# A change to a kernel

A Trainium2 kernel in Tile. Each change is traced through the code before it is run; then its result is given, and at the end why.

## The inputs

From the reference program:

~~~python
kernel_name = 'mk_xattn_ffn_d1_seqx_r4_fa3e8d'
~~~

The reference program's inputs, by name, type and shape:

~~~text
x: float32 [8, 256, 512]
fside_S2_0: float32 [256]
ctx_2048: float32 [8, 256, 512]
L0_xattn_k: float32 [32, 512]
L0_ffn_gate_w: float32 [8, 512]
L0_ffn_shared_wg: float32 [704, 512]
L0_ffn_shared_wu: float32 [704, 512]
L0_ffn_shared_wd: float32 [512, 704]
L0_ffn_exp_wg: float32 [8, 352, 512]
L0_ffn_exp_wu: float32 [8, 352, 512]
L0_ffn_exp_wd: float32 [8, 512, 352]
~~~

## The kernel

This version passes the check below.

~~~python
from contextlib import ExitStack
import concourse.bass as bass
import concourse.tile as tile
from concourse import mybir
from concourse.masks import make_identity
from concourse._compat import with_exitstack
F32 = mybir.dt.float32
I32 = mybir.dt.int32
AF = mybir.ActivationFunctionType
ALU = mybir.AluOpType
AX = mybir.AxisListType
PE = mybir.EngineType.PE
P = 128
B, D, L = 8, 256, 512
NH = 8
H = D // NH
NT = 16
R = D // NT
NTOK = NT * P
NLB = L // P
NCHUNK = 4
TPC = NT // NCHUNK
TC = TPC * P
NEXP = 8
FF = 352
F_TILES = [(0, 128), (128, 128), (256, 96)]
SFF = 2 * FF
NSF = 6
LAST = SFF % P
NGU = 2 * NLB * FF
NWD = len(F_TILES) * L
Q = 32
NQ = P // Q
HALVES = 2 * NTOK // P
CPE = NTOK // P
SQUARES = (7, 8, 9, 11, 12, 13, 14)
NPURE, NMIX, NCOND = 26, NEXP, 16
NSURE, NHALF = NPURE + NMIX, NMIX + NCOND
NBLK = NPURE + NHALF
HP = P // 2
SIN, SOUT = (0, 0, 1, 1), (0, 1, 1, 0)
BIN, BOUT = (1, 3, 0, 2), (0, 2, 1, 3)
STRAIGHT, TURNED = (6, 7, 4, 5, 3, 2, 5, 4), (2, 3)
TZ = [(d, d - 1) for d in STRAIGHT] + [(d - 1, d) for d in TURNED] + [(1, 0), (0, 1)]
NTZ = len(TZ) * HP
TZ_AT = {(0, 3): 0, (1, 3): 2, (0, 1): 4, (1, 2): 4, (0, 2): 6, (2, 3): 8}
TZ_10, TZ_01 = 10, 11
H9 = 10
EPS = 1e-5
CTXBUFS, TZBUFS = 5, 3
WARM, FILL = 5, 3
SCALE = 2.5
@with_exitstack
def tile_xattn_moe(
    ctx: ExitStack,
    tc: tile.TileContext,
    x: bass.AP,
    xv: bass.AP,
    cT: bass.AP,
    toep: bass.AP,
    skip: bass.AP,
    gwT: bass.AP,
    sgu: bass.AP,
    sd: bass.AP,
    egu: bass.AP,
    ed: bass.AP,
    out: bass.AP,
):
    nc = tc.nc
    V, G, A, T, S = nc.vector, nc.gpsimd, nc.scalar, nc.tensor, nc.sync
    ctx.enter_context(tc.manual_schedule())
    PS = bass.MemoryType.PSUM
    def pool(name, bufs=1, stack=ctx, **kw):
        return stack.enter_context(tc.tile_pool(name=name, bufs=bufs, **kw))
    shared_scope, conv_scope, ps_scope = ExitStack(), ExitStack(), ExitStack()
    const = pool("const")
    small = pool("small", 2)
    dram = pool("dram", space=bass.MemoryType.DRAM)
    rows = pool("rows", 4)
    shp = pool("shp", stack=shared_scope)
    cvp = pool("cvp", 3, stack=conv_scope, side="right")
    ps_acc = pool("ps_acc", 3, stack=ps_scope, space=PS)
    ps_tp = pool("ps_tp", 2, stack=ps_scope, space=PS)
    x1, x2, ctxT, tzs = {}, {}, {}, {}
    def load_tile(t):
        if t < NT:
            x1[t] = cvp.tile([P, L], F32, tag="x1", name=f"x1_{t}")
            S.dma_start(out=x1[t], in_=xv[t])
            ctxT[t] = cvp.tile([P, NLB + 2, B, R], F32, tag="ctx", name=f"ctxT_{t}", bufs=CTXBUFS)
            S.dma_start(out=ctxT[t], in_=cT[t])
    def load_residual(t):
        if 0 <= t < NT:
            x2[t] = shp.tile([P, L], F32, tag="x2", name=f"x2_{t}", bufs=9)
            S.dma_start(out=x2[t], in_=x[t])
    def load_toeplitz(h):
        if h < H:
            tzs[h] = cvp.tile([P, NTZ], F32, tag="tz", name=f"tz_{h}", bufs=TZBUFS)
            S.dma_start(out=tzs[h], in_=toep[h])
    load_tile(0)
    load_toeplitz(0)
    load_tile(1)
    load_toeplitz(1)
    ones = const.tile([P, P], F32, name="ones")
    G.memset(ones, 1.0)
    A.activation(const.tile([P, 1], F32, name="table_first"), ones[:, :1], AF.Sqrt)
    filler = rows.tile([P, 2 * P], F32, tag="xg", name="filler")
    G.memset(filler, 0.0)
    ident = const.tile([P, P], F32, name="ident")
    make_identity(nc, ident)
    skip_sb = const.tile([P, D], F32, name="skip_sb")
    S.dma_start(out=skip_sb, in_=skip.partition_broadcast(P))
    gw_sb = const.tile([P, NLB, 32], F32, name="gw_sb")
    G.memset(gw_sb, 0.0)
    S.dma_start(out=gw_sb[:, :, :NEXP], in_=gwT.rearrange("(k p) e -> p k e", p=P))
    load_tile(2)
    rank = const.tile([P, NEXP], F32, name="rank")
    base = const.tile([P, NEXP], F32, name="base")
    for e in range(NEXP):
        G.memset(rank[:, e : e + 1], float(NEXP - e))
        G.memset(base[:, e : e + 1], float(NTOK * e))
    upper = const.tile([P, P], F32, name="upper")
    G.memset(upper, 1.0)
    G.affine_select(
        out=upper,
        in_=upper,
        pattern=[[1, P]],
        compare_op=ALU.is_gt,
        fill=0.0,
        base=0,
        channel_multiplier=-1,
    )
    def iota(name, n, step, mult, base=0, dtype=F32):
        t = const.tile([P, n], dtype, name=name)
        G.iota(
            t,
            pattern=[[step, n]],
            base=base,
            channel_multiplier=mult,
            allow_small_or_imprecise_dtypes=True,
        )
        return t
    tokoff = iota("tokoff", NT, P, 1, base=-NTOK)
    lane = iota("lane", 1, 0, 1)
    place = const.tile([P, NEXP], F32, name="place")
    G.tensor_copy(place, base)
    xn_d = dram.tile([NTOK + P, L], F32, name="xn_d")
    xv_d = [dram.tile([P, L], F32, name=f"xv_d{t}") for t in range(NT)]
    cv_d = {t: dram.tile([P, L], F32, name=f"cv_d{t}") for t in SQUARES}
    NCOL = NEXP * CPE
    table = dram.tile([P * NCOL, 2], F32, name="table")
    zero = rows.tile([P, L], F32, tag="xg", name="zero")
    G.memset(zero, 0.0)
    S.dma_start(out=table.rearrange("(p c) f -> p (c f)", p=P), in_=zero[:, : 2 * NCOL])
    S.dma_start(out=xn_d[NTOK:, :], in_=zero)
    S.dma_start(out=out[NTOK:, :], in_=zero)
    entries = const.tile([P, NCHUNK, TPC, 2, 2], F32, name="entries")
    masks = []
    for n in range(2):
        G.tensor_copy(
            entries[:, :, :, n, 0], tokoff.rearrange("p (c i) -> p c i", c=NCHUNK)
        )
        masks.append(const.tile([P, 2 * TPC + 1, NEXP], F32, name=f"mask{n}"))
        G.memset(masks[n], 0.0)
    wsh = shp.tile([P, NLB, 2 * SFF], F32, name="wsh")
    wshd = shp.tile([P, NSF, L], F32, name="wshd")
    def load_shared():
        S.dma_start(out=wsh, in_=sgu)
        S.dma_start(
            out=wshd[:, : NSF - 1], in_=sd[: (NSF - 1) * P].rearrange("(t p) d -> p t d", p=P)
        )
        for half in range(2):
            S.dma_start(
                out=wshd[half * LAST : (half + 1) * LAST, NSF - 1], in_=sd[(NSF - 1) * P :]
            )
    def stats(mv, n, src):
        st = small.tile([P, V.BN_STATS_DIM], F32, tag="st", name=f"st{n}")
        V.bn_stats(st, src)
        V.bn_aggr(mv, st)
    eps = const.tile([P, 1], F32, name="eps")
    G.memset(eps, EPS)
    def root(n, var, scale):
        r = small.tile([P, 1], F32, tag="rstd", name=f"rstd{n}", bufs=3)
        A.activation(r, var, AF.Sqrt, scale=scale, bias=eps)
        return r
    def sums_of(src, scratch, n):
        mean = small.tile([P, 1], F32, tag="mean", name=f"mean{n}")
        var = small.tile([P, 1], F32, tag="var", name=f"var{n}")
        A.activation(scratch, src, AF.Identity, accum_out=mean)
        A.mul(mean, mean, -1.0 / L)
        A.activation(scratch, src, AF.Square, bias=mean, accum_out=var)
        return mean, var
    def bias_of(n, mean, r):
        nb = small.tile([P, 1], F32, tag="nb", name=f"nb{n}", bufs=3)
        A.mul(nb, mean, r)
        return r, nb
    def rstd_of(mv, n):
        r = root(n, mv[:, 1:2], 1.0)
        V.reciprocal(r, r)
        nb = small.tile([P, 1], F32, tag="nb", name=f"nb{n}", bufs=3)
        V.scalar_tensor_tensor(nb, mv[:, 0:1], -1.0, r, ALU.mult, ALU.mult)
        return r, nb
    def normed(xn, src, rb):
        A.activation(xn, src, AF.Identity, scale=rb[0], bias=rb[1])
    def transposed(dst, src, n):
        pt = ps_tp.tile([P, NLB, P], F32, tag="tp", name=f"pt{n}")
        for k in range(NLB):
            T.transpose(pt[:, k, :], src[:, k * P : (k + 1) * P], ident)
        A.copy(dst, pt)
    vT, convT, xfT, xn1, xn2 = {}, {}, {}, {}, {}
    def make_first_vT():
        vT[0] = cvp.tile([P, NLB, B, R], F32, tag="vT", name="vT_0")
        xn = xn1.pop(0)
        pt = ps_tp.tile([P, NLB, P], F32, tag="tp", name="ptv_0")
        for mb in range(NLB):
            k = BIN.index(mb)
            T.transpose(pt[:, k, :], xn[:, k * P : (k + 1) * P], ident)
        first = BIN.index(0)
        for at in slice(first, first + 1), slice(0, first), slice(first + 1, NLB):
            A.copy(vT[0][:, at].rearrange("p k b r -> p k (b r)"), pt[:, at])
    def make_vT(t):
        vT[t] = cvp.tile([P, NLB, B, R], F32, tag="vT", name=f"vT_{t}")
        transposed(vT[t].rearrange("p k b r -> p k (b r)"), xn1.pop(t), f"v_{t}")
    xq = {}
    def quarters(key, rows_d):
        xq[key] = cvp.tile([P, NQ, P], F32, tag="xq", name=f"xq_{key[0]}{key[1]}", bufs=3)
        for q in range(NQ):
            S.dma_start(
                out=xq[key][q * Q : (q + 1) * Q],
                in_=rows_d[:, q * P : (q + 1) * P].rearrange("(c b) m -> b c m", b=Q),
            )
    def squares_T(dst, key):
        V.transpose(
            dst.rearrange("p k (c b) -> p c k b", b=Q),
            xq.pop(key).rearrange("p c (k a) -> p c k a", a=Q),
        )
    ahead = {}
    def first_sums(t):
        if t >= NT:
            return
        xn1[t] = cvp.tile([P, NQ, NLB, Q], F32, tag="xn1", name=f"xn1_{t}", bufs=2)
        ahead[t] = sums_of(x1[t], xn1[t].rearrange("p s k a -> p (s k a)"), f"1_{t}")
    def first_root(t):
        mean, var = ahead[t]
        ahead[t] = mean, root(f"1_{t}", var, 1.0 / L)
    def first_norm(t):
        mean, r = ahead.pop(t)
        V.reciprocal(r, r)
        rb = bias_of(f"1_{t}", mean, r)
        xn = xn1.pop(t)
        normed(xn, x1.pop(t).rearrange("p (k s a) -> p s k a", s=NQ, a=Q), rb)
        A.dma_start(out=xv_d[t], in_=xn.rearrange("p s k a -> p (s k a)"))
    def square_vT(t):
        vT[t] = cvp.tile([P, NLB, B, R], F32, tag="vT", name=f"vT_{t}")
        squares_T(vT[t].rearrange("p k b r -> p k (b r)"), ("v", t))
    def second_norm(t, rb):
        xn = cvp.tile([P, L], F32, tag="xn2", name=f"xn2_{t}", bufs=2)
        normed(xn, x2[t], rb)
        A.dma_start(out=xn_d[t * P : (t + 1) * P, :], in_=xn)
        if t < NT - 1:
            return
        xn2[t] = cvp.tile([P, NLB, NQ, Q], F32, tag="xn1", name="xn2_kqa", bufs=2)
        A.copy(xn2[t], xn.rearrange("p (q k a) -> p k q a", q=NQ, a=Q))
    def xfT_of(t):
        c, i = divmod(t, TPC)
        if i == 0:
            xfT[c] = shp.tile([P, NLB, TPC, P], F32, tag="xfT", name=f"xfT_{c}", bufs=2)
        return xfT[c][:, :, i, :]
    def square_xfT(t):
        squares_T(xfT_of(t), ("f", t))
    def make_xfT(t):
        transposed(xfT_of(t), xn2.pop(t).rearrange("p k q a -> p (k q a)"), f"f_{t}")
    kvs, kss, boths = {}, {}, {}
    def head_cols(h):
        t, hh = divmod(h, 2)
        return t, slice(hh * NH, (hh + 1) * NH)
    def make_kv(h):
        if h >= H:
            return
        t, cols = head_cols(h)
        kv = cvp.tile([P, NLB, B, NH, NH], F32, tag="kv", name=f"kv_{h}")
        for mb in range(NLB):
            at = BIN.index(mb)
            G.tensor_tensor(
                kv[:, mb],
                vT[t][:, at, :, cols].unsqueeze(2).to_broadcast([P, B, NH, NH]),
                ctxT[t][:, at, :, cols].unsqueeze(3).to_broadcast([P, B, NH, NH]),
                ALU.mult,
            )
        kvs[h] = kv
        if h >= H9:
            ks = rows.tile([P, L], F32, tag="xg", name=f"ks_{h}")
            flat = kv.rearrange("p k b j i -> p k (b j i)")
            G.tensor_tensor(ks, flat[:, 0], flat[:, 1], ALU.add)
            td = cvp.tile([P, 2, P], F32, tag="td", name=f"td_{h}", bufs=2)
            tb = tzs[h][:, : 4 * P].rearrange("p (n m q) -> p n m q", n=2, m=2)
            G.tensor_tensor(td, tb[:, :, 0], tb[:, :, 1], ALU.subtract)
            kss[h] = ks, td
    def conv_products(h):
        kv, tz = kvs.pop(h).rearrange("p k b j i -> p k (b j i)"), tzs.pop(h)
        nine = h >= H9
        if nine:
            ks, td = kss.pop(h)
            same = ps_acc.tile([P, 2, L], F32, tag="acc", name=f"same_{h}")[:, 0]
        pss = {
            n: ps_acc.tile([P, 2, B, NH, NH], F32, tag="acc", name=f"cv_{h}_{n}")
            for n in ((1, 0) if nine else (0, 1))
        }
        places = [BOUT.index(lb) for lb in range(NLB)]
        banks = [pss[n // 2][:, n % 2].rearrange("p b j i -> p (b j i)") for n in places]
        half = slice(0, HP), slice(HP, P)
        whole = slice(0, P)
        total = [1, 2, 2, 3] if nine else [1, 2, 3, 4]
        left = [[n] * 2 for n in total]
        def product(lb, w, x, cols=whole):
            here = [n for n in range(2) if cols.start <= n * HP < cols.stop]
            first = left[lb][here[0]] == total[lb]
            for n in here:
                left[lb][n] -= 1
            T.matmul(
                banks[lb][cols],
                lhsT=w,
                rhs=x,
                start=first,
                stop=left[lb][here[0]] == 0,
            )
        def of(at, n=2, rows=whole):
            return tz[rows, at * HP : (at + n) * HP]
        def diagonal():
            for lb in range(NLB):
                product(lb, of(TZ_01 if SIN[lb] else TZ_10, 1), kv[:, lb], half[1 - SOUT[lb]])
            for lb in range(NLB):
                rows = half[SIN[lb]]
                at = TZ_10 if SIN[lb] else TZ_01
                product(lb, of(at, 1, rows), kv[rows, lb], half[SOUT[lb]])
        if h == 0:
            order = [(0, 1), (0, 2), (0, 3), (1, 2), (1, 3), None, (2, 3)]
        elif not nine:
            order = [None, (0, 2), (1, 2), (0, 1), (0, 3), (1, 3), (2, 3)]
        else:
            order = [(0, 1), (2, 3)]
            T.matmul(same, lhsT=of(TZ_AT[0, 2]), rhs=ks, start=True, stop=True)
            again, turned = [
                rows.tile([P, L], F32, tag="xg", name=f"{name}_{h}") for name in ("same", "turned")
            ]
            for n in range(2):
                A.copy(turned[half[n]], same[half[1 - n]])
            A.copy(again, same)
            boths[h] = {2: again, 3: turned}
        for pair in order:
            if pair is None:
                diagonal()
            else:
                mb, lb = pair
                product(lb, of(TZ_AT[pair]), kv[:, mb])
        if nine:
            product(3, td[:, 0], kv[:, 0])
            diagonal()
            product(2, td[:, 1], kv[:, 1])
        return pss
    def weigh(h, n, ps):
        t, cols = head_cols(h)
        if t not in convT:
            convT[t] = cvp.tile([P, NLB, B, R], F32, tag="conv", name=f"convT_{t}")
        for i, lb in enumerate(BOUT[2 * n : 2 * n + 2]):
            if lb in boths.get(h, ()):
                bank = ps[:, i].rearrange("p b j i -> p (b j i)")
                V.tensor_tensor(bank, bank, boths[h].pop(lb), ALU.add)
        prod = cvp.tile([P, 2 * B, NH, NH], F32, tag="prod", name=f"prod_{h}_{n}", bufs=1)
        two = slice(2 * n, 2 * n + 2)
        V.tensor_tensor(
            prod,
            ps.rearrange("p k b j i -> p (k b) j i"),
            ctxT[t][:, 2 + 2 * n : 4 + 2 * n, :, cols]
            .rearrange("p k b i -> p (k b) i")
            .unsqueeze(2)
            .to_broadcast([P, 2 * B, NH, NH]),
            ALU.mult,
        )
        V.tensor_reduce(
            convT[t][:, two, :, cols].rearrange("p k b j -> p (k b) j"), prod, AX.X, ALU.add
        )
    skips, sums = {}, {}
    BY_HEAD = "p k b (h i) -> p (k b h) i"
    def skip_products(t):
        if t >= NT:
            return
        s = cvp.tile([P, NLB, B, R], F32, tag="skip", name=f"skip_{t}")
        G.tensor_tensor(s, vT[t], ctxT[t][:, :NLB], ALU.mult)
        flat = s.rearrange("p k b r -> p (k b) r")
        G.tensor_tensor(
            flat,
            flat,
            skip_sb[:, t * R : (t + 1) * R].unsqueeze(1).to_broadcast([P, NLB * B, R]),
            ALU.mult,
        )
        skips[t] = s
    def skip_sum(t):
        if t >= NT:
            return
        n = 2 * B * 2
        sums[t] = small.tile([P, 3 * n], F32, tag="w", name=f"w_{t}")
        V.tensor_reduce(
            sums[t][:, : 2 * n], skips[t].rearrange(BY_HEAD, i=NH), AX.X, ALU.add
        )
    def skip_turn(t):
        if t >= NT:
            return
        n = 2 * B * 2
        for half in range(2):
            A.copy(
                sums[t][half * HP : (half + 1) * HP, 2 * n :],
                sums[t][(1 - half) * HP : (2 - half) * HP, :n],
            )
    def skip_spread(t):
        if t >= NT:
            return
        G.tensor_tensor(
            skips[t].rearrange(BY_HEAD, i=NH),
            ctxT[t][:, 2:].rearrange(BY_HEAD, i=NH),
            sums.pop(t)[:, 2 * B * 2 :].unsqueeze(2).to_broadcast([P, NLB * B * 2, NH]),
            ALU.mult,
        )
    def add_skip(t):
        V.tensor_tensor(convT[t], convT[t], skips.pop(t), ALU.add)
    res = {}
    def residual_T(t):
        pt = ps_tp.tile([P, NLB, P], F32, tag="tp", name=f"ptr_{t}")
        for k in range(NLB):
            T.transpose(pt[:, k, :], convT[t][:, k].rearrange("p b r -> p (b r)"), ident)
        res[t] = pt
    def residual_squares(t):
        rt = rows.tile([P, NQ, NLB, Q], F32, tag="xT", name=f"rt_{t}", bufs=3)
        V.transpose(
            rt,
            convT[t].rearrange("p k b r -> p k (b r)").rearrange("p k (j b) -> p j k b", b=Q),
        )
        S.dma_start(out=cv_d[t], in_=rt.rearrange("p j k a -> p (j k a)"))
        rd = rows.tile([P, NQ, NLB, Q], F32, tag="xT", name=f"rd_{t}", bufs=3)
        for j in range(NQ):
            S.dma_start(
                out=rd[j * Q : (j + 1) * Q].rearrange("p i k a -> p i (k a)"),
                in_=cv_d[t][:, j * P : (j + 1) * P].rearrange("(i b) m -> b i m", b=Q),
            )
        res[t] = rd.rearrange("p i k a -> p (i k a)")
    def add_residual(t):
        if t not in SQUARES:
            add_residual_T(t)
            return
        V.tensor_tensor(x2[t], x2[t], res.pop(t), ALU.add)
    def add_residual_T(t):
        ps = res.pop(t).rearrange("p k (i a) -> p k i a", a=Q)
        v = x2[t].rearrange("p (i k a) -> p k i a", i=NQ, a=Q)
        V.tensor_tensor(v, v, ps, ALU.add)
    lg, plT, picks = {}, {}, {}
    scatters = []
    def route_logits(c):
        pl = ps_tp.tile([P, TC], F32, tag="tp", name=f"pl_{c}")
        for k in range(NLB):
            T.matmul(
                pl[32 * k : 32 * (k + 1)],
                lhsT=gw_sb[:, k, :],
                rhs=xfT[c][:, k].rearrange("p i t -> p (i t)"),
                start=True,
                stop=True,
            )
        lg[c] = small.tile([P, TC], F32, tag="lg", name=f"lg_{c}")
        A.copy(lg[c], pl)
    def route_T(c):
        plT[c] = ps_tp.tile([P, TPC, P], F32, tag="tp", name=f"plT_{c}")
        for i in range(TPC):
            T.transpose(plT[c][:, i, :], lg[c][:, i * P : (i + 1) * P], ident)
    shape = [P, TPC, NEXP]
    def along(t):
        return t.unsqueeze(2).to_broadcast(shape)
    def route_scores(c):
        logit = small.tile(shape, F32, tag="logit", name=f"logit_{c}")
        V.tensor_reduce(
            logit,
            plT[c].rearrange("p i (k e) -> p i e k", k=NLB)[:, :, :NEXP, :],
            AX.X,
            ALU.add,
        )
        A.activation(plT[c][:, :, :NEXP], logit, AF.Sigmoid)
    def route_pick(c):
        def rt(name, s=shape, dtype=F32):
            return small.tile(s, dtype, tag=name, name=f"{name}_{c}")
        ps = plT.pop(c)
        def pt(n, m=NEXP):
            return ps[:, :, 32 * n : 32 * n + m]
        score, left, key = pt(0), pt(1), pt(2)
        best = rt("best", [P, TPC])
        top, sel = [], []
        for n in range(2):
            src = left if n else score
            top.append(rt(f"top{n}", [P, TPC]))
            sel.append(rt(f"sel{n}"))
            V.tensor_reduce(top[n], src, AX.X, ALU.max)
            V.tensor_tensor(key, src, along(top[n]), ALU.is_equal)
            V.tensor_tensor(key, key, rank.unsqueeze(1).to_broadcast(shape), ALU.mult)
            V.tensor_reduce(best, key, AX.X, ALU.max)
            V.tensor_tensor(sel[n], key, along(best), ALU.is_equal)
            if n == 0:
                V.scalar_tensor_tensor(left, sel[0], -2.0, score, ALU.mult, ALU.add)
        second, den = pt(3, 1)[:, :, 0], ps[:, :, 3 * 32 + 1]
        V.tensor_reduce(second, left, AX.X, ALU.max)
        V.tensor_tensor(den, top[0], second, ALU.add)
        V.tensor_scalar(den, den, 1e-20, 1.0 / SCALE, ALU.add, ALU.mult)
        V.reciprocal(den, den)
        entry = entries[:, c]
        for n in range(2):
            V.tensor_tensor(entry[:, :, n, 1], top[n], den, ALU.mult)
        mask = masks[c % 2]
        V.tensor_tensor(key, key, along(best), ALU.is_equal)
        V.tensor_tensor(mask[:, TPC : 2 * TPC], sel[0], key, ALU.add)
        picks[c] = (sel, entry, mask)
    ranks = {}
    def route_ranks(c):
        _, _, mask = picks[c]
        ps = ps_tp.tile([P, TPC + 1, NEXP], F32, tag="tp", name=f"rk_{c}")
        for n in range(TPC + 1):
            T.matmul(
                ps.rearrange("p i e -> p (i e)"),
                lhsT=ones if n else upper,
                rhs=mask[:, TPC - n : 2 * TPC + 1 - n].rearrange("p i e -> p (i e)"),
                start=(n == 0),
                stop=(n == TPC),
            )
        ranks[c] = ps
    def route_places(c):
        def rt(name, s=shape, dtype=F32):
            return small.tile(s, dtype, tag=name, name=f"{name}_{c}")
        sel, entry, _ = picks.pop(c)
        ps = ranks.pop(c)
        pos = ps[:, :TPC]
        V.tensor_tensor(pos, pos, place.unsqueeze(1).to_broadcast(shape), ALU.add)
        V.tensor_tensor(place, place, ps[:, TPC], ALU.add)
        for n in range(2):
            at, to = rt("at"), rt(f"to{n}", [P, TPC], I32)
            V.tensor_tensor(at, pos, sel[n], ALU.mult)
            with nc.allow_low_precision(reason="whole numbers below 2**14"):
                V.tensor_reduce(to, at, AX.X, ALU.add)
            for i in range(TPC):
                ins = G.indirect_dma_start(
                    out=table,
                    out_offset=bass.IndirectOffsetOnAxis(ap=to[:, i : i + 1], axis=0),
                    in_=entry[:, i, n, :],
                    in_offset=None,
                    bounds_check=P * NCOL - 1,
                    oob_is_err=True,
                )
                tc.declare_no_dep(ins.ins, group="table", reason="no two rows have one place")
                tc.add_to_no_dep_group("table", ins.ins)
                scatters.append(ins)
    hTs = {}
    owed = []
    def up_step(c, ft):
        if ft == 0:
            hTs[c] = shp.tile([P, NSF, TC], F32, tag="hT", name=f"hT_{c}")
        rhs = [xfT[c][:, k].rearrange("p i t -> p (i t)") for k in range(NLB)]
        pair = ps_acc.tile([P, 2, TC], F32, tag="acc", name=f"gu_{c}_{ft}")
        def product(n, m0, m):
            ps = pair[:, n]
            for k in range(NLB):
                T.matmul(
                    ps, lhsT=wsh[:, k, m0 : m0 + m], rhs=rhs[k], start=(k == 0), stop=(k == NLB - 1)
                )
            return ps
        if ft < NSF - 1:
            w = P
            g = product(0, ft * 2 * P, P)
            u = product(1, ft * 2 * P + P, P)
        else:
            w = LAST
            g = product(0, ft * 2 * P, 2 * w)
            u = g[w:]
        sg = shp.tile([P, TC], F32, tag="sg", name=f"sg_{c}_{ft}", bufs=2)
        A.activation(sg[:w], g[:w], AF.Sigmoid)
        def rest():
            V.tensor_tensor(sg[:w], sg[:w], g[:w], ALU.mult)
            if ft < NSF - 1:
                V.tensor_tensor(hTs[c][:, ft, :], sg, u, ALU.mult)
                return
            for half in range(2):
                V.tensor_tensor(
                    by_half(hTs[c][half * w : (half + 1) * w, ft], half),
                    by_half(sg[:w], half),
                    by_half(u, half),
                    ALU.mult,
                )
        owed.append(rest)
    def by_half(a, half):
        return a.rearrange("p (i h t) -> p i h t", h=2, t=P)[:, :, half]
    pair, both = [], []
    def down_step(c, i):
        t = c * TPC + i
        if i % 2 == 0:
            both.append(ps_acc.tile([P, 2, L], F32, tag="acc", name=f"dn_{t}"))
        ps = both[-1][:, i % 2]
        for ft in range(NSF - 1):
            T.matmul(
                ps,
                lhsT=hTs[c][:, ft, i * P : (i + 1) * P],
                rhs=wshd[:, ft, :],
                start=(ft == 0),
                stop=False,
            )
        pair.append((t, ps))
        if i % 2 == 0:
            return
        for half, (tt, pp) in enumerate(pair):
            at = slice(half * LAST, (half + 1) * LAST)
            j = tt - c * TPC
            T.matmul(
                pp,
                lhsT=hTs[c][at, NSF - 1, j * P : (j + 1) * P],
                rhs=wshd[at, NSF - 1, :],
                start=False,
                stop=True,
            )
        ready = pair[:]
        pair.clear()
        def rest():
            for tt, pp in ready:
                V.tensor_tensor(x2[tt], pp, x2[tt], ALU.add)
                S.dma_start(out=out[tt * P : (tt + 1) * P, :], in_=x2[tt])
        owed.append(rest)
    def down_steps(c, i, n):
        for j in range(i, i + n):
            down_step(c, j)
    steps = []
    for c in range(NCHUNK):
        steps += [(8 * c + 10, up_step, c, ft) for ft in range(NSF)]
        n = 2 if c < NCHUNK - 2 else 1
        steps += [(8 * c + 10, down_steps, c, i, n) for i in range(0, TPC, n)]
    def settle():
        while owed:
            owed.pop(0)()
    def g(name, s, dtype=F32):
        return const.tile(s, dtype, name=name)
    def block_experts():
        V.tensor_tensor(place, place, base, ALU.subtract)
        counts = small.tile([P, TC], F32, tag="lg", name="counts")
        full = counts[:, : NEXP * CPE].rearrange("p (e i) -> p e i", i=CPE)
        V.tensor_tensor(
            full,
            place.unsqueeze(2).to_broadcast([P, NEXP, CPE]),
            thresh.unsqueeze(1).to_broadcast([P, NEXP, CPE]),
            ALU.is_gt,
        )
        nblk = g("nblk", [P, NEXP])
        V.tensor_reduce(nblk, full, AX.X, ALU.add)
        V.tensor_scalar_max(nblk, nblk, 1.0)
        ends = g("ends", [P, 2 * NEXP])
        V.tensor_copy(ends[:, 0:1], nblk[:, 0:1])
        for e in range(1, NEXP):
            V.tensor_tensor(ends[:, e : e + 1], ends[:, e - 1 : e], nblk[:, e : e + 1], ALU.add)
        gap = g("gap", [P, NEXP])
        V.tensor_scalar(gap, nblk, -1.0, float(CPE), ALU.mult, ALU.add)
        V.memset(gap[:, NEXP - 1 :], 1000.0)
        full_k = [P, NPURE, NEXP]
        past = counts[:, : NEXP * NPURE].rearrange("p (k e) -> p k e", e=NEXP)
        V.tensor_tensor(
            past,
            blockno.unsqueeze(2).to_broadcast(full_k),
            ends[:, :NEXP].unsqueeze(1).to_broadcast(full_k),
            ALU.is_ge,
        )
        ek = g("ek", [P, NPURE], I32)
        with nc.allow_low_precision(reason="whole numbers below 8"):
            V.tensor_reduce(ek, past[:, :, : NEXP - 1], AX.X, ALU.add)
        V.tensor_tensor(past, past, gap.unsqueeze(1).to_broadcast(full_k), ALU.mult)
        col = g("col", [P, NPURE])
        V.tensor_reduce(col, past, AX.X, ALU.add)
        V.tensor_tensor(col, col, blockno, ALU.add)
        pick = g("pick", [P, NPURE])
        V.tensor_scalar(pick, col, lane, None, ALU.is_equal)
        return ek, pick, nblk, ends
    def half_experts(nblk, ends):
        odd = g("odd", [P, NEXP])
        V.scalar_tensor_tensor(odd, nblk, -float(P), place, ALU.mult, ALU.add)
        V.tensor_scalar(odd, odd, float(HP), None, ALU.is_gt)
        V.tensor_scalar(ends[:, :NEXP], ends[:, :NEXP], 2.0, None, ALU.mult)
        V.tensor_scalar(nblk, nblk, 2.0, None, ALU.mult)
        begin = g("begin", [P, 1])
        V.tensor_scalar_max(begin, ends[:, NEXP - 1 : NEXP], 2.0 * NPURE)
        for e in range(NEXP):
            at = NEXP + e
            V.tensor_tensor(
                ends[:, at : at + 1],
                ends[:, at - 1 : at] if e else begin,
                odd[:, e : e + 1],
                ALU.add,
            )
        skip_by = g("skip_by", [P, 2 * NEXP])
        most = NEXP - 1
        V.tensor_scalar(skip_by[:, :NEXP], nblk, -1.0, float(HALVES), ALU.mult, ALU.add)
        V.tensor_tensor(skip_by[:, NEXP:-1], skip_by[:, :most], nblk[:, 1:], ALU.add)
        V.tensor_tensor(skip_by[:, NEXP:-1], skip_by[:, NEXP:-1], odd[:, :most], ALU.subtract)
        turn = skip_by[:, most:NEXP]
        V.tensor_scalar(turn, turn, nblk[:, 0:1], ends[:, most:NEXP], ALU.add, ALU.add)
        V.tensor_scalar(turn, turn, begin, -float(HALVES * NEXP), ALU.subtract, ALU.add)
        V.memset(skip_by[:, -1:], 4096.0)
        segs = [P, NHALF, 2 * NEXP]
        past = small.tile([P, TC], F32, tag="lg", name="past_half")[:, : NHALF * 2 * NEXP]
        past = past.rearrange("p (i e) -> p i e", e=2 * NEXP)
        V.tensor_tensor(
            past,
            halfno.unsqueeze(2).to_broadcast(segs),
            ends.unsqueeze(1).to_broadcast(segs),
            ALU.is_ge,
        )
        V.tensor_tensor(past, past, skip_by.unsqueeze(1).to_broadcast(segs), ALU.mult)
        half = g("half", [P, NHALF])
        V.tensor_reduce(half, past, AX.X, ALU.add)
        V.tensor_tensor(half, half, halfno, ALU.add)
        experts = [P, NHALF, NEXP - 1]
        V.tensor_tensor(
            past[:, :, : NEXP - 1],
            half.unsqueeze(2).to_broadcast(experts),
            expert_thresh.unsqueeze(1).to_broadcast(experts),
            ALU.is_ge,
        )
        eh = g("eh", [P, NHALF], I32)
        with nc.allow_low_precision(reason="whole numbers below 8"):
            V.tensor_reduce(eh, past[:, :, : NEXP - 1], AX.X, ALU.add)
        any_half = g("any_half", [P, 2, NHALF])
        for n in range(2):
            V.tensor_scalar(any_half[:, n], half, float(-n), lane2, ALU.add, ALU.is_equal)
        first_half = g("first_half", [P, NEXP])
        V.tensor_scalar(first_half, first_block, lane, None, ALU.is_equal)
        used = g("used", [P, 1], I32)
        V.tensor_copy(used, ends[:, 2 * NEXP - 1 :])
        return eh, any_half, first_half, used
    def load_table():
        tab = const.tile([P, P, 2], F32, name="tab")
        second, first = slice(HP, P), slice(0, HP)
        by_block = table.rearrange("(k b) f -> k b f", b=P)
        most = P - 16
        for p0, p1, to, k0, half in (
            (0, P, first, 0, second),
            (0, most, second, 1, first),
            (most, P - 1, second, most + 1, first),
            (P - 1, P, second, 0, first),
        ):
            ins = S.dma_start(out=tab[p0:p1, to], in_=by_block[k0 : k0 + p1 - p0, half])
            for s in scatters:
                tc.add_manual_dep(
                    ins.ins,
                    s.ins.name,
                    mybir.DependencyInfo(
                        mybir.DependencyClass.Sync, mybir.DependencyReason.DATA
                    ),
                    reason="the table's rows come from all of them",
                )
        return tab
    row = g("row", [P, NBLK], I32)
    second_row = g("second_row", [HP, NMIX], I32)
    gate = g("gate", [P, NBLK])
    def lay_rows(to, ps, name, at=slice(0, P)):
        spare = g(name, [P, to.shape[1]])
        V.tensor_scalar(spare[at], ps, 0.0, lane[at], ALU.is_equal, ALU.mult)
        V.scalar_tensor_tensor(to, ps, float(NTOK), spare[at], ALU.add, ALU.add)
    def slots(tab, pick):
        ps = ps_tp.tile([P, 2, NPURE], F32, tag="tp", name="slots_ps")
        for f in range(2):
            T.matmul(ps[:, f, :], lhsT=tab[:, :, f], rhs=pick, start=True, stop=True)
        lay_rows(row[:, :NPURE], ps[:, 0, :], "spare")
        V.tensor_copy(gate[:, :NPURE], ps[:, 1, :])
    def half_slots(any_half, first_half):
        ps = ps_tp.tile([P, 3, NHALF], F32, tag="tp", name="halves_ps")
        halves = [slice(n * HP, (n + 1) * HP) for n in range(2)]
        for f in range(2):
            for n in range(2):
                T.matmul(
                    ps[halves[0], f],
                    lhsT=tab[:, halves[n], f],
                    rhs=any_half[:, n],
                    start=(n == 0),
                    stop=(n == 1),
                )
        for at, f, to in ((1, 0, 0), (1, 1, 1), (0, 0, 2)):
            T.matmul(
                ps[halves[at], to, :NMIX],
                lhsT=tab[:, halves[1], f],
                rhs=first_half,
                start=True,
                stop=True,
            )
        for n, m in enumerate((NHALF, NMIX)):
            at, cols = halves[n], slice(NPURE, NPURE + m)
            lay_rows(row[at, cols], ps[at, 0, :m], f"spare_{n}", at)
            V.tensor_copy(gate[at, cols], ps[at, 1, :m])
        lay_rows(second_row, ps[halves[0], 2, :NMIX], "spare_2", halves[0])
    def first_of_all(t):
        mv = small.tile([P, V.BN_AGGR_DIM], F32, tag="mv", name=f"mvp_{t}")
        stats(mv, f"p_{t}", x1[t])
        xn1[t] = cvp.tile([P, L], F32, tag="xn1", name=f"xn1_{t}", bufs=2)
        r = root(f"p_{t}", mv[:, 1:2], 1.0)
        V.reciprocal(r, r)
        V.tensor_scalar(xn1[t], x1.pop(t), mv[:, 0:1], r, ALU.subtract, ALU.mult)
    first_of_all(0)
    warm = ps_acc.tile([P, 2, L], F32, tag="acc", name="warm")[:, 0, : 2 * P]
    def fill(n):
        for _ in range(n):
            T.matmul(warm, lhsT=ones, rhs=filler, start=True, stop=True)
    fill(WARM)
    make_first_vT()
    fill(FILL)
    make_kv(0)
    first_of_all(1)
    make_kv(1)
    skip_products(0)
    lane2 = iota("lane2", 1, 0, 2)
    blockno = iota("blockno", NPURE, 1, 0)
    halfno = iota("halfno", NHALF, 1, 0, base=2 * NPURE)
    thresh = iota("thresh", CPE, P, 0, base=P)
    expert_thresh = iota("expert_thresh", NEXP - 1, HALVES, 0, base=HALVES)
    first_block = iota("first_block", NEXP, CPE, 0, base=-1)
    G.memset(first_block[:, 0:1], float(P - 1))
    todo = iter(steps)
    done = 0
    def step():
        nonlocal done
        _, f, *a = next(todo)
        f(*a)
        done += 1
    for h in range(H):
        t, odd = divmod(h, 2)
        load_toeplitz(h + 2)
        if not odd:
            load_tile(t + 3)
            load_residual(t - 1)
        elif t == NT - 1:
            load_residual(t)
        if h == 3:
            load_shared()
        if odd and t + 2 < NT:
            first_root(t + 2)
        c, r = divmod(h - 10, 8)
        if c >= 0 and r == 2:
            route_scores(c)
        settle()
        pss = conv_products(h)
        if h > 1 and not odd:
            skip_turn(t)
        if not odd:
            first_sums(t + 2)
        elif t + 2 < NT:
            first_norm(t + 2)
            quarters(("v", t + 2), xv_d[t + 2])
        nine, picks_here = h >= H9, c >= 0 and r == 2
        if not nine:
            weigh(h, 0, pss[0])
        if odd and t > 0:
            add_residual(t - 1)
            mv = small.tile([P, V.BN_AGGR_DIM], F32, tag="mv", name=f"mv_{h}")
            stats(mv, f"2_{t}", x2[t - 1])
            rt = root(f"2_{t}", mv[:, 1:2], 1.0)
            V.reciprocal(rt, rt)
            nb = small.tile([P, 1], F32, tag="nb", name=f"nb2_{t}", bufs=3)
            V.tensor_scalar(nb, mv[:, 0:1], rt, -1.0, ALU.mult, ALU.mult)
            second_norm(t - 1, (rt, nb))
            quarters(("f", t - 1), xn_d[(t - 1) * P : t * P, :])
        if not odd and t > 0:
            add_skip(t - 1)
            if t - 1 in SQUARES:
                residual_squares(t - 1)
            if t + 1 < NT:
                square_vT(t + 1)
            if t > 1 and not picks_here:
                square_xfT(t - 2)
        if picks_here:
            route_pick(c)
        if c >= 0 and r == 4:
            route_places(c)
        if nine:
            weigh(h, 1, pss[1])
            weigh(h, 0, pss[0])
            if picks_here:
                square_xfT(t - 2)
        else:
            weigh(h, 1, pss[1])
        if odd or h == 0:
            skip_sum(t + odd)
        if h == 0:
            skip_turn(0)
        if h == 0:
            make_vT(1)
        if h == 0:
            make_kv(2)
        if not odd:
            skip_spread(t)
        if h > 0:
            make_kv(h + 2)
        if not odd:
            skip_products(t + 1)
        while done < h - 9 + h // (H - 1) and steps[done][0] <= h:
            settle()
            step()
        if not odd and t > 0 and t - 1 not in SQUARES:
            residual_T(t - 1)
        if c >= 0:
            if r == 0:
                route_logits(c)
            if r == 1:
                route_T(c)
            if r == 3:
                route_ranks(c)
    last_t, last_c = NT - 1, NCHUNK - 1
    settle()
    add_skip(last_t)
    square_xfT(last_t - 1)
    step()
    residual_T(last_t)
    settle()
    add_residual(last_t)
    mv = small.tile([P, V.BN_AGGR_DIM], F32, tag="mv", name="mv_last")
    stats(mv, "2_last", x2[last_t])
    second_norm(last_t, rstd_of(mv, "_last"))
    step()
    make_xfT(last_t)
    conv_scope.close()
    wgu_pool = pool("wgu", side="right", reuse_waits="tile")
    wgu_sb = wgu_pool.tile([P, NEXP, NGU], F32, name="wgu_sb")
    for e in range(NEXP):
        S.dma_start(out=wgu_sb[:, e], in_=egu[e])
    step()
    assert done == len(steps) - NSF - TPC
    route_logits(last_c)
    settle()
    step()
    route_T(last_c)
    route_scores(last_c)
    route_pick(last_c)
    settle()
    step()
    route_ranks(last_c)
    route_places(last_c)
    ek, pick, nblk, ends = block_experts()
    eh, any_half, first_half, used = half_experts(nblk, ends)
    tab = load_table()
    settle()
    for n in range(3):
        step()
        settle()
    step()
    slots(tab, pick)
    half_slots(any_half, first_half)
    settle()
    xn_q = xn_d.rearrange("t (q l) -> (t q) l", q=NQ)
    xgs, xTs, eks = {}, {}, {}
    late = []
    def send_late():
        while late:
            send, *half = late.pop()
            send(*half)
    picked_ds = {}
    def rows_in(b):
        return P if b < NSURE else HP
    def gather(b):
        n = rows_in(b)
        own = rows if b < NSURE else spare
        picked = own.tile([P, L], F32, tag="picked", name=f"picked_{b}", bufs=2 if b < NSURE else 1)
        G.indirect_dma_start(
            out=picked[:n],
            out_offset=None,
            in_=xn_d,
            in_offset=bass.IndirectOffsetOnAxis(ap=row[:n, b : b + 1], axis=0),
            bounds_check=NTOK + P - 1,
            oob_is_err=True,
        )
        picked_d = dram.tile([n, L], F32, name=f"picked_d_{b}")
        S.dma_start(out=picked_d, in_=picked[:n])
        picked_ds[b] = picked_d
    def bring(b):
        n, picked_d = rows_in(b), picked_ds.pop(b)
        xgs[b] = (rows if b < NSURE else spare).tile([P, NQ, P], F32, tag="xg", name=f"xg_{b}")
        for q in range(NQ):
            S.dma_start(
                out=xgs[b][q * Q : (q + 1) * Q, : n // Q],
                in_=picked_d[:, q * P : (q + 1) * P].rearrange("(c b) m -> b c m", b=Q),
            )
    def load_ek(b):
        i = b - NPURE
        e = nc.values_load(
            ek[0:1, b : b + 1] if i < 0 else eh[0:1, i : i + 1], engines=[PE], min_val=0,
            max_val=NEXP - 1 if i >= 0 else min(b, NEXP - 1),
            skip_runtime_bounds_check_because="an expert is a count of at most seven",
        )
        eks[b] = [(slice(0, P if i < 0 else HP), e)]
        if 0 <= i < NMIX:
            eks[b].append((slice(HP, P), i))
    def weights(sb, b, e, at, n):
        most = NEXP if b >= NPURE else min(b + 1, NEXP)
        w = sb[:, :most].rearrange("p e f -> p (e f)")
        at = e * sb.shape[2] + at
        return w[:, at : at + n] if isinstance(e, int) else w[:, bass.ds(at, n)]
    def block_T(b):
        own = (rows, 3) if b < NSURE else (spare, 1)
        nq = rows_in(b) // Q
        xTs[b] = own[0].tile([P, NLB, NQ, Q], F32, tag="xT", name=f"xT_{b}", bufs=own[1])
        V.transpose(
            xTs[b][:, :, :nq].rearrange("p k c b -> p c k b"),
            xgs.pop(b)[:, :nq].rearrange("p c (k a) -> p c k a", a=Q),
        )
    AHEAD = 2
    FIRST = 7
    seq = list(range(NPURE))
    for i in range(NMIX):
        seq.insert(FIRST + i + i // 4 * 4, NPURE + i)
    for k in range(AHEAD + 3):
        gather(seq[k])
        if k:
            bring(seq[k - 1])
    for k in range(AHEAD):
        load_ek(seq[k])
    for k in range(TPC):
        step()
        settle()
        if k <= AHEAD:
            block_T(seq[k])
    ps_scope.close()
    shared_scope.close()
    wd_pool = pool("wd", reuse_waits="tile")
    wd_sb = wd_pool.tile([P, NEXP, NWD], F32, name="wd_sb")
    def load_wd(e):
        if e >= NEXP:
            return
        wde = wd_sb[:, e].rearrange("p (t d) -> p t d", d=L)
        S.dma_start(
            out=wde[:, 0:2, :], in_=ed[e, 0 : 2 * P].rearrange("(t p) d -> p t d", p=P)
        )
        S.dma_start(out=wde[: FF - 2 * P, 2, :], in_=ed[e, 2 * P : FF])
    for e in range(AHEAD):
        load_wd(e)
    blk = pool("blk", 3, reuse_waits="tile")
    ps_y = pool("ps_y", 2, space=PS, reuse_waits="tile")
    ps_b = pool("ps_b", 2, space=PS, reuse_waits="tile")
    spare = pool("spare", reuse_waits="tile")
    ps_spare = pool("ps_spare", space=PS, reuse_waits="tile")
    NF = len(F_TILES)
    hs, hTb = {}, {}
    def block_up(k, last):
        n = rows_in(k)
        ps = (ps_b if k < NSURE else ps_spare).tile([P, 2, L], F32, tag="up", name=f"up_{k}")
        for m in range(2):
            for j in range(NLB):
                for at, e in eks[k]:
                    T.matmul(
                        ps[at, m, :FF],
                        lhsT=xTs[k][:, j].rearrange("p c b -> p (c b)")[:, at],
                        rhs=weights(wgu_sb, k, e, (m * NLB + j) * FF, FF),
                        start=(j == 0),
                        stop=(j == NLB - 1),
                    )
        hk = (blk if k < NSURE else spare).tile([P, FF], F32, tag="h", name=f"h_{k}")
        A.activation(hk[:n], ps[:n, 0, :FF], AF.Sigmoid)
        V.tensor_tensor(hk[:n], hk[:n], ps[:n, 0, :FF], ALU.mult)
        xTs.pop(k)
        if not last:
            V.tensor_tensor(hk[:n], hk[:n], ps[:n, 1, :FF], ALU.mult)
            hs[k] = hk
            return
        hp = blk.tile([P, NF, NQ, Q], F32, tag="hp", name=f"hp_{k}", bufs=1)
        for q0, q1, n in ((0, NQ - 1, NF), (NQ - 1, NQ, NF - 1)):
            squares = slice(q0 * NF * Q, (q0 * NF + (q1 - q0) * n) * Q)
            V.tensor_tensor(
                hp[:, :n, q0:q1].rearrange("p t q a -> p q t a"),
                hk[:, squares].rearrange("p (q t a) -> p q t a", t=n, a=Q),
                ps[:, 1, squares].rearrange("p (q t a) -> p q t a", t=n, a=Q),
                ALU.mult,
            )
        hs[k] = hp
    def last_hT(k):
        hp = hs.pop(k).rearrange("p t q a -> p (t q a)")
        pt = ps_y.tile([P, NF, P], F32, tag="dn", name=f"hT_ps_{k}")
        hT = blk.tile([P, NF, NQ, Q], F32, tag="hT", name=f"hTb_{k}")
        for ft, (f0, fw) in enumerate(F_TILES):
            T.transpose(pt[:fw, ft], hp[:, f0 : f0 + fw], ident)
        A.copy(hT[:, : NF - 1].rearrange("p t c b -> p t (c b)"), pt[:, : NF - 1])
        V.tensor_copy(hT[:fw, NF - 1].rearrange("p c b -> p (c b)"), pt[:fw, NF - 1])
        hTb[k] = hT
    def block_hT(k):
        hk = hs.pop(k)
        hT = (blk if k < NSURE else spare).tile([P, NF, NQ, Q], F32, tag="hT", name=f"hTb_{k}")
        for c in range(rows_in(k) // Q):
            for q in range(NQ):
                n = min(NF, FF // Q - q * NF)
                V.transpose(
                    hT[q * Q : (q + 1) * Q, :n, c],
                    hk[c * Q : (c + 1) * Q, q * NF * Q : (q * NF + n) * Q].rearrange(
                        "p (t a) -> p t a", a=Q
                    ),
                )
        hTb[k] = hT
    def block_down(k):
        if k < NSURE:
            ps = ps_y.tile([P, L], F32, tag="dn", name=f"y_{k}")
        else:
            ps = ps_spare.tile([P, 2, L], F32, tag="up", name=f"y_{k}")[:, 0]
        hT = hTb.pop(k)
        for ft, (_, fw) in enumerate(F_TILES):
            for at, e in eks[k]:
                T.matmul(
                    ps[at],
                    lhsT=hT[:fw, ft].rearrange("p c b -> p (c b)")[:, at],
                    rhs=weights(wd_sb, k, e, ft * L, L)[:fw],
                    start=(ft == 0),
                    stop=(ft == NF - 1),
                )
        y = (blk if k < NSURE else spare).tile([P, L], F32, tag="y", name=f"ys_{k}", bufs=4 if k < NSURE else 1)
        n = rows_in(k)
        A.activation(y[:n], ps[:n], AF.Copy, scale=gate[:n, k : k + 1])
        def send(at, index, col):
            G.indirect_dma_start(
                out=out,
                out_offset=bass.IndirectOffsetOnAxis(
                    ap=index[: at.stop - at.start, col : col + 1], axis=0
                ),
                in_=y[at],
                in_offset=None,
                bounds_check=NTOK + P - 1,
                oob_is_err=True,
                compute_op=ALU.add,
            )
        send(eks[k][0][0], row, k)
        if len(eks[k]) > 1:
            late.append((send, slice(HP, P), second_row, k - NPURE))
    more = nc.values_load(
        used[0:1, 0:1], min_val=2 * NPURE, max_val=2 * NPURE + NHALF,
        skip_runtime_bounds_check_because="the rows fill at most so many halves",
    )
    def rest_of_blocks():
        with tc.If(more > 2 * NPURE + NMIX):
            for b in range(NSURE, NBLK):
                gather(b)
                bring(b)
                load_ek(b)
                block_T(b)
                block_up(b, False)
                block_hT(b)
                block_down(b)
    last = NSURE - 1
    for k in range(NSURE):
        if k + AHEAD < NSURE:
            load_ek(seq[k + AHEAD])
            if k > 0:
                block_T(seq[k + AHEAD])
        load_wd(k + AHEAD)
        if k + AHEAD + 3 < NSURE:
            gather(seq[k + AHEAD + 3])
        if k + AHEAD + 2 < NSURE:
            bring(seq[k + AHEAD + 2])
        send_late()
        if k == FIRST - 1:
            rest_of_blocks()
        block_up(seq[k], k == last)
        if k < last:
            block_hT(seq[k])
        if 2 <= k < last - 1:
            block_down(seq[k - 2])
        if k >= last - 2:
            block_down(seq[k - 1])
    last_hT(seq[last])
    block_down(seq[last])
def _orders():
    import numpy as np
    l = np.arange(L).reshape(NLB, 2, HP)
    ins = [l[mb, ::-1] if SIN[mb] else l[mb] for mb in BIN]
    outs = [l[lb, ::-1] if SOUT[lb] else l[lb] for lb in BOUT]
    ins, outs = [np.concatenate(o).reshape(L) for o in (ins, outs)]
    return ins, outs, outs.reshape(NLB, NQ, Q).transpose(1, 0, 2).reshape(L)
def _laid_out(a):
    import numpy as np
    def by_quarter(w):
        return w.reshape(NQ, NLB, Q, -1).transpose(1, 0, 2, 3).reshape(L, -1)
    ins, outs, rows = _orders()
    a = {n: v[..., rows] if v.shape[-1] == L and n != "L0_xattn_k" else v for n, v in a.items()}
    a["L0_ffn_shared_wd"], a["L0_ffn_exp_wd"] = (
        a["L0_ffn_shared_wd"][rows],
        a["L0_ffn_exp_wd"][:, rows],
    )
    ins, outs = np.argsort(rows)[ins], np.argsort(rows)[outs]
    lag = np.arange(HP)[None, :] - np.arange(HP)[:, None]
    padded = np.concatenate([np.zeros((H, P), np.float32), a["L0_xattn_k"]], axis=1)
    toep = np.concatenate(
        [
            np.concatenate([padded[:, P + d * HP + lag] for d in above_below], axis=1)
            for above_below in TZ
        ],
        axis=2,
    )
    x = a["x"].reshape(B, NT, R, L).transpose(1, 0, 2, 3).reshape(NT, P, L)
    c = a["ctx_2048"].reshape(B, NT, R, L)
    c = np.concatenate([c[..., ins], c[..., outs[2 * P :]]], axis=-1).reshape(B, NT, R, NLB + 2, P)
    g, u = a["L0_ffn_shared_wg"].T, a["L0_ffn_shared_wu"].T
    cols = [w[:, f : f + P] for f in range(0, SFF, P) for w in (g, u)]
    sgu = np.concatenate(cols, axis=1)
    sgu = by_quarter(sgu).reshape(NLB, P, 2 * SFF).transpose(1, 0, 2)
    gu = np.stack([a["L0_ffn_exp_wg"], a["L0_ffn_exp_wu"]], axis=1)
    gu = gu.reshape(NEXP, 2, FF, NQ, NLB, Q).transpose(0, 3, 5, 1, 4, 2)
    nf = len(F_TILES)
    squares = [q * nf + t for t in range(nf) for q in range(NQ) if q * nf + t < FF // Q]
    order = [s * Q + a for s in squares for a in range(Q)]
    return {
        "x": x,
        "xv": x[..., ins],
        "cT": c.transpose(1, 4, 3, 0, 2),
        "toep": toep,
        "skip": a["fside_S2_0"],
        "gwT": by_quarter(a["L0_ffn_gate_w"].T),
        "sgu": sgu,
        "sd": a["L0_ffn_shared_wd"].T,
        "egu": gu.reshape(NEXP, P, NGU),
        "ed": a["L0_ffn_exp_wd"].transpose(0, 2, 1)[:, order],
    }
def kernel(**inputs):
    import numpy as _np
    import concourse.bacc as _bacc
    from concourse.bass_utils import run_bass_kernel_spmd as _run
    given = _laid_out({n: _np.asarray(v) for n, v in inputs.items()})
    nc = _bacc.Bacc("TRN2", target_bir_lowering=False, num_devices=1)
    arrays, args = {}, []
    for name, a in given.items():
        a = _np.ascontiguousarray(a)
        arrays[f"in_{name}_dram"] = a
        args.append(
            nc.dram_tensor(
                f"in_{name}_dram", a.shape, mybir.dt.from_np(a.dtype), kind="ExternalInput"
            ).ap()
        )
    args.append(nc.dram_tensor("out_0_dram", (NTOK + P, L), F32, kind="ExternalOutput").ap())
    with tile.TileContext(nc) as tc:
        tile_xattn_moe(tc, *args)
    r = _run(nc, [arrays], core_ids=[0])
    o = r.results[0]["out_0_dram"][:NTOK, _np.argsort(_orders()[2])].reshape(NT, B, R, L)
    return _np.ascontiguousarray(o.transpose(1, 0, 2, 3)).reshape(B, D, L)
~~~

## The check

Each version is built for the chip and then run in the instruction-level simulator with its race detector on. The run must end, and the outputs must be finite and agree with the reference within bounds. A version can fail by a data race, a semaphore race, a deadlock, NaN or inf, wrong values, a read of memory that it has not written, or a refusal by the build. The simulator fills memory that was never written with NaN and refuses most reads of bytes that still belong to an earlier tile. Tile gives a tile its slot at its first write; tiles of one tag take their slots in the order in which the code first writes them, while other ready work may be reordered; a deadlock over slots is found when the kernel is built.

## Change 1, to the kernel above

~~~diff
--- before.py
+++ after.py
@@ -309,29 +309,42 @@
         banks = [pss[n // 2][:, n % 2].rearrange("p b j i -> p (b j i)") for n in places]
         half = slice(0, HP), slice(HP, P)
         whole = slice(0, P)
-        total = [1, 2, 2, 3] if nine else [1, 2, 3, 4]
-        left = [[n] * 2 for n in total]
+        others = [0, 1, 1, 2] if nine else [0, 1, 2, 3]
+        total = [[n + 1 + (half_of != SOUT[lb]) for half_of in range(2)] for lb, n in enumerate(others)]
+        left = [list(n) for n in total]
         def product(lb, w, x, cols=whole):
             here = [n for n in range(2) if cols.start <= n * HP < cols.stop]
-            first = left[lb][here[0]] == total[lb]
+            first = left[lb][here[0]] == total[lb][here[0]]
             for n in here:
                 left[lb][n] -= 1
-            T.matmul(
+            return T.matmul(
                 banks[lb][cols],
                 lhsT=w,
                 rhs=x,
                 start=first,
-                stop=left[lb][here[0]] == 0,
+                stop=all(left[lb][n] == 0 for n in here),
             )
         def of(at, n=2, rows=whole):
             return tz[rows, at * HP : (at + n) * HP]
         def diagonal():
+            def corner(lb, same_in, same_out):
+                n = SIN[lb] if same_in else 1 - SIN[lb]
+                at = TZ_01 if (n == 0) == (same_in == same_out) else TZ_10
+                cols = half[SOUT[lb] if same_out else 1 - SOUT[lb]]
+                return product(lb, of(at, 1, half[n]), kv[half[n], lb], cols)
+            second = [corner(lb, False, False) for lb in range(NLB)]
             for lb in range(NLB):
-                product(lb, of(TZ_01 if SIN[lb] else TZ_10, 1), kv[:, lb], half[1 - SOUT[lb]])
+                corner(lb, True, True)
             for lb in range(NLB):
-                rows = half[SIN[lb]]
-                at = TZ_10 if SIN[lb] else TZ_01
-                product(lb, of(at, 1, rows), kv[rows, lb], half[SOUT[lb]])
+                ins = corner(lb, True, False)
+                tc.add_manual_dep(
+                    ins.ins,
+                    second[lb].ins.name,
+                    mybir.DependencyInfo(
+                        mybir.DependencyClass.Sync, mybir.DependencyReason.DATA
+                    ),
+                    reason="two halves of the array add to one place of a bank",
+                )
         if h == 0:
             order = [(0, 1), (0, 2), (0, 3), (1, 2), (1, 3), None, (2, 3)]
         elif not nine:
~~~

### Trace

1. One hunk, in `conv_products`.
- `total` becomes a count per (lb, half), built from `others`. `first` compares per half, `stop` needs every touched half at 0, and `product` returns its matmul.
- In `diagonal`, the 128-row product into `half[1 - SOUT[lb]]` is split into two 64-row products, `corner(lb, False, False)` and `corner(lb, True, False)`. The old second loop becomes `corner(lb, True, True)`, issued between them.
- A manual Sync edge runs from `second[lb]` to `corner(lb, True, False)`.
- Touched: `tz` columns 640..767, `kv`, the PSUM tiles of tag `acc` (`banks`). No new tile, so space is unchanged.

2. Do the values stay the same? The old full product used `W = TZ_01 if SIN[lb] else TZ_10` over all 128 rows. In `corner`, `at = TZ_01 if (n == 0) == (same_in == same_out)`.
- (False, False), SIN=0: n=1, False == True is False, TZ_10, rows 64..127. SIN=1: n=0, TZ_01, rows 0..63. Both equal W.
- (True, False), SIN=0: n=0, True == False is False, TZ_10, rows 0..63. SIN=1: n=1, False == False, TZ_01, rows 64..127. Both equal W and cover the other rows. The columns are `half[1 - SOUT[lb]]` in both.
- (True, True), SIN=0: n=0, TZ_01, rows 0..63. SIN=1: n=1, TZ_10. The old line was `at = TZ_10 if SIN[lb] else TZ_01` with `rows = half[SIN[lb]]` into `half[SOUT[lb]]`, which is identical.

The sums agree up to fp32 rounding order.

3. Counts. With SOUT = (0,1,1,0) and h < 10, `total` = [[1,2],[3,2],[4,3],[4,5]]. Pairs into lb 1, 2, 3 number 1, 2, 3, matching `others`. For h ≥ 10, `total` = [[1,2],[3,2],[3,2],[3,4]]. Whole products: (0,1) into lb 1, (2,3) and `td[:, 0]` into lb 3, `td[:, 1]` into lb 2, giving 0, 1, 1, 2. The comprehension reads `lb` and `n` from its outer loop and `SOUT` as a global, so all names resolve.

4. Start flags. Each `banks[lb]` is 8·8·8 = 512 fp32, one whole 2 KiB bank, and `places` = [0,2,1,3] gives four different banks. The Trainium skill, "PSUM — Partial Sum Buffer", states that a first matmul clears the written-bits of its bank only on the quadrants it writes.
- h=0: lb 0 starts half 1 at (False, False) (2 == 2) and half 0 at (True, True) (1 == 1). The (True, False) corner has left 1 ≠ 2 and adds. lb 1, 2, 3 were started by (0,1), (0,2), (0,3). After `diagonal`, lb 3 has left [1,1], and (2,3) closes it with `stop`.
- h=5 (diagonal first): every half starts at its first corner, and the two halves lie in disjoint quadrants (partitions 0..63, 64..127). lb 1 ends the diagonal at [1,1], lb 2 at [2,2], lb 3 at [3,3]. Pair (0,2) sees `left[2][0]` = 2 ≠ 4, so it adds onto bits that are set in both halves.
- h=10 and h=31: lb 1 starts at (0,1), lb 3 at (2,3). lb 2 starts each half in the diagonal, ends at [1,1], and `product(2, td[:, 1], ...)` sees 1 ≠ 3, adds and stops.

No start clears an open group's quadrants.

5. Stop flags. Where a whole product is the last write to a bank, the halves hold equal counts when it comes, so `all(...)` fires on that write. At h=0, lb 1 stops half 1 at (True, True) and half 0 at (True, False), each the last write to that half.

6. Operands. `lhsT` is `tz[half[n], 64 columns]` and `rhs` is `kv[half[n], lb]`, both starting at partition 0 or 64; the output starts at partition 0 or 64. The Trainium skill, "TensorE: Matmul & The Clock Gate", requires the tile row to match the operands' start partition and the tile column the output's, which holds here. `tz` is written whole by `load_toeplitz` and `kv` whole by `make_kv`. Bytes read are the same as before.

7. Row tiles in one bank. The PSUM page warns that different row tiles cannot write one bank at once, measures the collision for one bank × quadrant, and measures different quadrants of a bank as independent for engine pairs. Queue order does not keep row tiles apart. Corners as (rows → output half):

| lb | (F,F) | (T,T) | (T,F) |
|---|---|---|---|
| 0 | 1→1 | 0→0 | 0→1 |
| 1 | 1→0 | 0→1 | 0→0 |
| 2 | 0→0 | 1→1 | 1→0 |
| 3 | 0→1 | 1→0 | 1→1 |

- (F,F) and (T,F): different row tiles, same bank, same quadrants. This is the colliding pair. `tc.add_manual_dep(ins.ins, second[lb].ins.name, ... Sync ...)` makes the later wait on the earlier, with the argument order of `load_table`, where the reader `ins.ins` waits on each scatter.
- (T,T) and (T,F): same row tile, program order holds.
- (F,F) and (T,T): different row tiles, same bank, opposite output halves, so disjoint quadrants. No edge joins them.

8. Does the unguarded (F,F)/(T,T) pair collide? For lb 0, (F,F) writes partitions 64..127 and (T,T) writes 0..63, with three matmuls to other banks between. No byte and no bank × quadrant is shared. At the measured granularity this is no collision. The vendor sentence quoted on that page says "same bank" without the quadrant, and the detector's granularity is not printed; that risk remains. The author's edges cover exactly the same-quadrant pairs.

9. Neighbours on TensorE. Whole products before and after use all 128 rows. A full-row matmul shares row groups with each corner, so it is not a different row tile of the same tiling, and matmuls start and end in program order. Example: at h=10 `product(3, td[:, 0], ...)` precedes the corners and `product(2, td[:, 1], ...)` follows (T,F) of lb 3. Adjacent corners within a loop go to different banks.

10. Deadlock? Each edge points from a later TensorE instruction to an earlier one on the same queue, eight instructions back; (F,F) needs nothing issued after it. All sit outside the `tc.If`. No explicit wait was removed: the readers in `weigh` still depend on all writers of `pss[n]` through Tile's tracking. Whether the builder keeps a Sync edge between two TensorE instructions lies in lines that are not printed.

11. Weighing. Values, start and stop flags, operands and space all check out. The riskiest new access is `corner(lb, True, False)` adding into the quadrants that `second[lb]` wrote from the other row tile, and the `tc.add_manual_dep` line closes it. A lesser risk is a bank-wide conflict between (F,F) and (T,T), which write disjoint quadrants; if flagged it would be a PSUM race. The forecast is a pass.

Verdict before the run: it passes the check (chance of passing: 73 in 100).

### Result

The version failed with a data race.

~~~text
PsumBankConflict: PSUM bank conflict (core 0): PE WRITE(cv_0_0_251) and the earlier PE WRITE(cv_0_0_251) both use PSUM bank 2, partitions 64-95, and nothing orders them: the earlier instruction is PE instruction #18 and engine PE is only synchronized with PE instructions through #9. PSUM collision: two Tensor Engine matmuls from different row tiles (stationary operands at SBUF partitions 64 and 0, tiling mode 64x64) write the same PSUM bank quadrant (partitions 64-127 and 64-127) without ordering. The PE array runs different row tiles of one tiling mode concurrently; on trn2 this is NRT error 1004 (PSUM_COLLISION) at 4 or more fp32 columns per matmul and silently wrong sums at 1-2 columns.
Prior Instruction I-258 :  PE Matmult out=[dt.float32@cv_0_0_251_set+65536:[[1024, 64], [1, 512]]] in=[dt.float32@kv_0_210_set+131072:[[2048, 64], [1, 512]], dt.float32@tz_0_84_set+49792:[[768, 64], [1, 64]]] start_tensor_calc=True stop_tensor_calc=False tile_size=(64, 64) tile_position=(64, 64) 
Current Instruction I-266 :  PE Matmult out=[dt.float32@cv_0_0_251_set+65536:[[1024, 64], [1, 512]]] in=[dt.float32@kv_0_210_set:[[2048, 64], [1, 512]], dt.float32@tz_0_84_set+640:[[768, 64], [1, 64]]] start_tensor_calc=False stop_tensor_calc=True tile_size=(64, 64) tile_position=(0, 64) 
~~~

## Trying a fix

I-258 is `corner(0, False, False)` of head 0 (stationary operand from partition 64) and I-266 is `corner(0, True, False)` (from partition 0). Both write partitions 64-127 of bank 2 in 64x64 mode. Eight matmuls separate their starts, but queue order does not hold row tiles apart. The earlier one is #18, after 12 warm-up matmuls and transposes and five whole products; PE is synchronized only through #9, the last of `make_first_vT`'s transposes. So the `tc.add_manual_dep` edge set no wait, likely because both ends sit on TensorE. The split product set the fault off, for all four `lb`. A repair needs a wait that passes through another engine. An in-place ScalarE copy of `tz` columns 703 and 704, after the (True, True) loop, makes ordinary tracked dependencies and leaves the bank alone.

~~~diff
--- before.py
+++ after.py
@@ -333,17 +333,12 @@
                 cols = half[SOUT[lb] if same_out else 1 - SOUT[lb]]
                 return product(lb, of(at, 1, half[n]), kv[half[n], lb], cols)
-            second = [corner(lb, False, False) for lb in range(NLB)]
+            for lb in range(NLB):
+                corner(lb, False, False)
             for lb in range(NLB):
                 corner(lb, True, True)
+            seam = tz[:, TZ_01 * HP - 1 : TZ_01 * HP + 1]
+            A.copy(seam, seam)
             for lb in range(NLB):
-                ins = corner(lb, True, False)
-                tc.add_manual_dep(
-                    ins.ins,
-                    second[lb].ins.name,
-                    mybir.DependencyInfo(
-                        mybir.DependencyClass.Sync, mybir.DependencyReason.DATA
-                    ),
-                    reason="two halves of the array add to one place of a bank",
-                )
+                corner(lb, True, False)
         if h == 0:
             order = [(0, 1), (0, 2), (0, 3), (1, 2), (1, 3), None, (2, 3)]
~~~

Columns 703 and 704 end `TZ_10` and begin `TZ_01`, so the copy must wait for the corners that read them, and each (True, False) corner must wait for the copy. The values stay, no tile is added, and each wait points backward in the code. I-262, the disjoint (True, True) corner, drew no complaint before I-266. The remaining risk is a conflict in a later head or a simulator rule on the in-place write; both look small. Chance of passing: 86 in 100.

The patched version passed the check.

The run confirms a real wait between the two row tiles; it was not run on a chip. The patch cures the race but adds order: each (True, False) corner needs to wait only for the (False, False) corner of its own `lb`, and now it waits for all four of those and for all four (True, True) corners. "A repair needs a wait that passes through another engine" is not shown by the run, and it is too strict: one 128-row matmul, as before the change, makes no such pair. The reason given for the lost edge is a guess at left-out lines. Seven matmuls stand between I-258 and I-266; I-266 is the eighth after I-258.

## Why change 1 failed

The rule that decides is the one in the Trainium skill, "PSUM — Partial Sum Buffer": software must synchronise different row tiles of one tiling mode that write one bank × quadrant. Between two TensorE accesses to a bank of one tile, with no other engine's access between them, Tile gives queue order alone. Before the change one 128-row matmul summed both row halves, so no such pair existed.

On a chip an overlap at 512 columns gives error 1004; whether this pair overlaps is not run.

The trace in hindsight. Step 7 found the colliding pair, then closed it wrongly: the edge "makes the later wait on the earlier, with the argument order of `load_table`". Only the argument order was checked. In `load_table` an `S.dma_start` waits on GpSimd scatters, across engines; here both ends are `T.matmul` on one queue, as `return T.matmul(` shows. No printed line of the passing kernel has a Sync edge between two matmuls. Step 8's "The author's edges cover exactly the same-quadrant pairs" names the right pairs but rests on the same edges, which did not hold the reported pair.

Step 10 admitted that it was unknown whether the builder keeps such an edge, yet step 11 stated that "the `tc.add_manual_dep` line closes it". The open question should have lowered the chance of passing; the builder's lines themselves are not printed.

The second risk, in step 8, the (False, False) and (True, True) corners in disjoint quadrants, stays unguarded in the patched version. The simulator accepts it; on the chip it is not run, and the vendor sentence that step 8 cites names the whole bank.

To carry over. When a change makes different row tiles of one tiling mode write the same PSUM bank × quadrant, check that the later one is held by a real wait for the earlier one's completion or an explicit drain, or give each row tile its own bank. Here a manual Sync edge from matmul to matmul gave none, and a ScalarE copy between them, over `tz` columns that the corners read, did.
